# A change to a kernel

A Trainium2 kernel in raw Bass. Each change is traced through the code before it is run; then its result is given, and at the end why.

## The inputs

The reference program's inputs, by name, type and shape:

~~~text
x: float32 [625, 768]
src: int32 [20625]
dst: int32 [20625]
L0_gnn_W: float32 [768, 768]
L0_gnn_b: float32 [768]
L0_mix_W_qkv: float32 [768, 2304]
L0_mix_W_proj: float32 [768, 768]
L0_mix_b_proj: float32 [768]
L0_mix_proj_mat: float32 [266, 64]
L0_ffn_gate_w: float32 [768, 16]
L0_ffn_gate_b: float32 [16]
L0_ffn_fc1_w: float32 [16, 768, 1536]
L0_ffn_fc1_b: float32 [16, 1536]
L0_ffn_ln_w: float32 [16, 1536]
L0_ffn_ln_b: float32 [16, 1536]
L0_ffn_fc2_w: float32 [16, 1536, 768]
L0_ffn_fc2_b: float32 [16, 768]
~~~

## The kernel

This version passes the check below. Parts that the changes do not touch are left out, as marked.

~~~python
import math
from contextlib import ExitStack
import concourse.bass as bass
from concourse import mybir
F32 = mybir.dt.float32
F32R = mybir.dt.float32r
BF16 = mybir.dt.bfloat16
F16 = mybir.dt.float16
I32 = mybir.dt.int32
U32 = mybir.dt.uint32
ALU = mybir.AluOpType
ACT = mybir.ActivationFunctionType
AX = mybir.AxisListType
N, D = 625, 768
TP, NT = 125, 5
C = D // 128
EDGES = 20625
ET = EDGES // TP
HALF = 313
PACK = 4096
CHUNK, CHUNKS = 28, 5
LASTC = ET - CHUNK * CHUNKS
RING = 4
H, HD, M = 12, 64, 266
MC = 89
MP = 3 * MC
E, F = 16, 1536
FC = F // 128
LN_EPS, FEAT_EPS = 1e-5, 1e-4
NEG = -1e9
TOPK = 3
SLOTS = 128
BLOCKS = NT + (E - 1) + (N * TOPK - (E - 1)) // SLOTS
TW = BLOCKS + 2
ROUND = 12582912.0
EXPERT, LAST_OF, NEW_BEFORE, GROUP1, GROUP2 = range(5)
RMAX = bass.bass_isa.ReduceOp.max
TSPLIT = [(0, 320), (320, N)]
STG = 3
class Chain:
    def __init__(self, eng, sem, base=0):
        self.eng, self.sem, self.base, self.n = eng, sem, base, 0
    def __call__(self, ins):
        ins.then_inc(self.sem, 1)
        self.n += 1
        self.eng.wait_ge(self.sem, self.base + self.n)
def row(v):
    return v.rearrange("(a n) -> a n", a=1)
def rsqrt(dve, link, y, v, half, tmp):
    seed_i, v_i = y.bitcast(I32), v.bitcast(I32)
    link(dve.tensor_scalar(seed_i, v_i, 1, None, ALU.arith_shift_right))
    link(dve.tensor_scalar(seed_i, seed_i, -1.0, float(0x5F3759DF), ALU.mult, ALU.add))
    link(dve.tensor_scalar(half, v, -0.5, None, ALU.mult))
    for _ in range(3):
        link(dve.tensor_tensor(tmp, y, y, ALU.mult))
        link(dve.tensor_tensor(tmp, tmp, half, ALU.mult))
        link(dve.scalar_tensor_tensor(out=y, in0=tmp, scalar=1.5, in1=y, op0=ALU.add, op1=ALU.mult))
def gps_kernel(nc, x, src, dst, gnn_w, gnn_b, w_qkv, w_proj, b_proj, proj_mat, gate_w, gate_b,
               fc1_w, fc1_b, ln_w, ln_b, fc2_w, fc2_b, out, xn2_dram, table_dram):
    ctx = ExitStack()
    with ctx:
        base0 = (nc.sbuf_base + 31) // 32 * 32
        def at(name, offset, shape, dt=F32):
            return nc.alloc_sbuf_tensor_at(name, shape, dt, offset=base0 + offset)
        KB6 = F * 4
        w1hi = at("w1hi", 0, [128, C, F], F32R)
        w1lo = at("w1lo", 6 * KB6, [128, C, F], F32R)
        w2hi = at("w2hi", 12 * KB6, [128, FC, D], F32R)
        w2lo = at("w2lo", 18 * KB6, [128, FC, D], F32R)
        stage = at("stage", 24 * KB6, [128, STG, F])
        LOOP = 27 * KB6
        xg = at("xg", LOOP, [128, D])
# ... lines 73 to 78 left out
        SMALL = LOOP + 30720 + 3104
# ... lines 80 to 108 left out
        r0 = 119296
        def rt(name, shape, dt=F32):
            nonlocal r0
            size = 4 if dt != BF16 else 2
            t = at(name, r0, shape, dt)
            r0 += (math.prod(shape[1:]) * size + 31) // 32 * 32
            return t
# ... lines 116 to 143 left out
        s0 = SMALL
        def small(name, shape, dt=F32):
            nonlocal s0
            size = 2 if dt in (BF16, F16) else 4
            t = at(name, s0, shape, dt)
            s0 += (math.prod(shape[1:]) * size + 31) // 32 * 32
            return t
# ... lines 151 to 180 left out
        bank = [ctx.enter_context(nc.psum_tensor(f"bank{b}", [128, 512], F32)) for b in range(8)]
# ... lines 182 to 184 left out
        def sem(name):
            return ctx.enter_context(nc.semaphore(name))
        plan, uses, turn = {}, [0] * 8, 0
        def groups(keys, banks):
            nonlocal turn
            for key in keys:
                b = banks[turn % len(banks)]
                turn += 1
                uses[b] += 1
                plan[key] = (b, uses[b])
# ... lines 195 to 208 left out
        def q_groups(i):
            groups([("ddq", i, h) for h in range(H)], R8)
        def o_groups(i):
            for g in range(2):
                for h in range(6 * g, 6 * g + 6):
                    groups([("q1t", i, h)], R8)
                groups([("o", i, g)], R8)
# ... lines 216 to 226 left out
        def fill(pe, key):
            b, n = plan[key]
            if n > 1:
                pe.wait_ge(free[b], n - 1)
            return bank[b]
        def filled(last, key):
            last.then_inc(full[plan[key][0]], 1)
        def read(eng, key):
            b, n = plan[key]
            eng.wait_ge(full[b], n)
            return bank[b]
        def emptied(ins, key):
            ins.then_inc(free[plan[key][0]], 1)
        def sems(names):
            return [sem(n) for n in names.split()]
        ld_x, ld_idx, ld_bias, ld_qkv, ld_wg, ld_proj, ld_gate, ld_ln, ld_wp, ld_eb, ld_gb, ld_table = sems(
            "ld_x ld_idx ld_bias ld_qkv ld_wg ld_proj ld_gate ld_ln ld_wp ld_eb ld_gb ld_table")
        st_x1, st_xn2, st_pad, st_slot = sems("st_x1 st_xn2 st_pad st_slot")
        const_ok, route_const, sel_ok, dve_own, passed = sems("const_ok route_const sel_ok dve_own passed")
        xn_ok, x_biased, edges_ok, oh_free, oh_ready, adj_full, adj_read, unpacked, pk_free, adj_ok, deg_ok = sems(
            "xn_ok x_biased edges_ok oh_free oh_ready adj_full adj_read unpacked pk_free adj_ok deg_ok")
        xt_ok, vones_ok, sq_ok, sq_used, kmax_ok, kall_ok, kbias_ok, kexp_ok, k1_ok = sems(
            "xt_ok vones_ok sq_ok sq_used kmax_ok kall_ok kbias_ok kexp_ok k1_ok")
        qbias_ok, q1_ok, q1_free, q1t_used, ao_ok, bsplit_ok, bl_zero = sems("qbias_ok q1_ok q1_free q1t_used ao_ok bsplit_ok bl_zero")
        x1_ok, xn2_ok, pad_ok, sc_ok, ex_ok, member_ok, slots_ok, btab_ok = sems(
            "x1_ok xn2_ok pad_ok sc_ok ex_ok member_ok slots_ok btab_ok")
        ld_stage = [sem(f"ld_stage{s}") for s in range(STG)]
        w_hi, w_lo, w1_used, w2_used = sems("w_hi w_lo w1_used w2_used")
        gidx_ok, gathered, x_turned, xthi_ok, xtlo_ok = sems("gidx_ok gathered x_turned xthi_ok xtlo_ok")
        fc1_ok, gelu_ok, ln_own, ln_ok, h_turned, v_scaled, hthi_ok, htlo_ok = sems(
            "fc1_ok gelu_ok ln_own ln_ok h_turned v_scaled hthi_ok htlo_ok")
        fc2_ok, y_ok, sidx_ok, scattered = sems("fc2_ok y_ok sidx_ok scattered")
        def done(eng, key):
            b, n = plan[key]
            eng.wait_ge(full[b], n)
        def taken(eng, key):
            b, n = plan[key]
            eng.wait_ge(free[b], n)
        def turn_tokens(pe, name, rows, ready, per_tile):
            for kind, k in T8:
                ps = fill(pe, (name, kind, k))
                if kind == "c":
                    todo = [(k, i, i) for i in range(4)]
                else:
                    todo = [(c, 4, c - k) for c in range(k, min(C, k + 4))]
                for c, i, place in todo:
                    pe.wait_ge(ready, per_tile * (i + 1))
                    last = pe.transpose(ps[:, place * TP:(place + 1) * TP], rows[:, i, c::C], ident[0:TP, 0:TP])
                filled(last, (name, kind, k))
        def take_turned(act, name, to):
            for kind, k in T8:
                ps = read(act, (name, kind, k))
                if kind == "c":
                    ins = act.activation(to[:, k, 0:4 * TP], ps[:, 0:4 * TP], ACT.Copy)
                else:
                    n = min(C, k + 4) - k
                    ins = act.activation(to[:, k:k + n, 4 * TP:N],
                                         ps[:, 0:n * TP].rearrange("p (c t) -> p c t", t=TP), ACT.Copy)
                emptied(ins, (name, kind, k))
        def all_turned(eng, name):
            for kind, k in T8:
                taken(eng, (name, kind, k))
        def edge(plane, t):
            return ef[:, plane, bass.ds(t, 1)]
        def take_q1t(eng, i, h, copy):
            n = H * i + h
            ps = read(eng, ("q1t", i, h))
            if n >= 3:
                eng.wait_ge(q1t_used, n - 2)
            emptied(copy(q1t[:, n % 3, :, :], ps[0:MC, 0:3 * TP].rearrange("p (m t) -> p m t", m=3)), ("q1t", i, h))
        def target(parts, u):
            w1, w2, second = parts
            return w2[:, 2 * u:2 * u + 2, :].rearrange("p c n -> p (c n)") if second else w1[:, u, :]
        def split_hi(act, second, g, u):
            act.wait_ge(ld_stage[u % STG], 16 * (C // STG * g + u // STG + 1))
            act.activation(target((w1hi, w2hi, second), u), stage[:, u % STG, :], ACT.Copy).then_inc(w_hi, 1)
        def split_lo(dve, second, g, u):
            dve.wait_ge(w_hi, C * g + u + 1)
            dve.tensor_tensor(target((w1lo, w2lo, second), u), stage[:, u % STG, :],
                              target((w1hi, w2hi, second), u).bitcast(F32), ALU.subtract).then_inc(w_lo, 1)
        def entry(eng, r, j, top):
            return eng.value_load(btab[0:1, r, bass.ds(j, 1)], min_val=0, max_val=top)
        block = ctx.enter_context(nc.Block())
        @block.sync
        def _(sp):
            sp.dma_start(src_i[:, 0, :], src.rearrange("(p k) -> p k", p=TP)).then_inc(ld_idx, 16)
            sp.dma_start(src_i[:, 1, :], dst.rearrange("(p k) -> p k", p=TP)).then_inc(ld_idx, 16)
            sp.dma_start(xs[:, :, :], x.rearrange("(i p) d -> p i d", p=TP)).then_inc(ld_x, 16)
            sp.dma_start(bias2[:, 0, :], row(gnn_b).broadcast_to([TP, D])).then_inc(ld_bias, 16)
            sp.dma_start(bias2[:, 1, :], row(b_proj).broadcast_to([TP, D])).then_inc(ld_bias, 16)
            for m in range(3):
                rows = min(MC, M - MC * m)
                for half in range(2):
                    sp.dma_start(prow[0:rows, m, HD * half:HD * half + HD],
                                 proj_mat[MC * m:MC * m + rows, :]).then_inc(ld_proj, 16)
            sp.dma_start(wqkv[:, :, :], w_qkv.rearrange("(p c) n -> p c n", c=C)).then_inc(ld_qkv, 16)
            sp.dma_start(wg[:, :, :], gnn_w.rearrange("(p c) n -> p c n", c=C)).then_inc(ld_wg, 16)
            sp.dma_start(gatew[:, :, :], gate_w.rearrange("(p c) n -> p c n", c=C)).then_inc(ld_gate, 16)
            sp.dma_start(lnw[:, :, :], ln_w.rearrange("e (p c) -> p e c", c=FC)).then_inc(ld_ln, 16)
            sp.dma_start(lnb[:, :, :], ln_b.rearrange("e (p c) -> p e c", c=FC)).then_inc(ld_ln, 16)
            done(sp, ("gnn", NT - 1, 1))
            sp.dma_start(wp[:, :, :], w_proj.rearrange("(p c) n -> p c n", c=C)).then_inc(ld_wp, 16)
            sp.wait_ge(bl_zero, 1)
            for g in range(3):
                sp.dma_start(bl[32 * g:32 * g + E, 0:F], fc1_b).then_inc(ld_eb, 16)
                sp.dma_start(bl[32 * g:32 * g + E, F:F + D], fc2_b).then_inc(ld_eb, 16)
            fc1_units = fc1_w.rearrange("e (p c) n -> e p c n", c=C)
            fc2_units = fc2_w.rearrange("e (p c) n -> e p (c n)", c=FC)
            def load(second, e, g, units):
                for u in units:
                    sp.wait_ge(w_lo, C * g + u + 1)
                    of = fc2_units[bass.ds(e, 1), :, F * u:F * u + F] if second else fc1_units[bass.ds(e, 1), :, u, :]
                    sp.dma_start(stage[:, u % STG, :], of.rearrange("a p n -> (a p) n")).then_inc(ld_stage[u % STG], 16)
            load(False, 0, 0, range(C))
            load(True, 0, 1, range(STG))
            done(sp, ("o", NT - 1, 1))
            sp.dma_start(gateb[:, :], row(gate_b).broadcast_to([TP, E])).then_inc(ld_gb, 16)
            for i in range(NT):
                sp.wait_ge(x1_ok, i + 1)
                sp.dma_start(out[TP * i:TP * i + TP, :], xs[:, i, :]).then_inc(st_x1, 16)
                sp.wait_ge(xn2_ok, i + 1)
                sp.dma_start(xn2_dram[TP * i:TP * i + TP, :], xn2[:, i, :]).then_inc(st_xn2, 16)
            sp.wait_ge(pad_ok, 1)
            sp.dma_start(xn2_dram[N:N + 1, :], padrow[0:1, :]).then_inc(st_xn2, 16)
            sp.wait_ge(route_const, 2)
            sp.dma_start(table_dram.rearrange("(p w) a -> p w a", p=128), padt[:, :, :]).then_inc(st_pad, 16)
            sp.wait_ge(st_slot, 16 * 4 * NT)
            sp.dma_start(table[:, :, :], table_dram.rearrange("(p w) a -> p w a", p=128)).then_inc(ld_table, 16)
            load(True, 0, 1, range(STG, C))
            sp.wait_ge(btab_ok, 1)
            nb = sp.value_load(btab[0:1, LAST_OF, TW:TW + 1], min_val=NT + E - 1, max_val=BLOCKS)
            def load_second(j):
                with sp.If(entry(sp, NEW_BEFORE, j, 1)):
                    e = entry(sp, EXPERT, j - 1, E - 1)
                    load(True, e, entry(sp, GROUP2, e, 2 * E), range(C))
            with sp.Fori(1, nb) as j:
                load_second(j)
                with sp.If(entry(sp, LAST_OF, j, 1)):
                    e = entry(sp, EXPERT, j + 1, E - 1)
                    load(False, e, entry(sp, GROUP1, e, 2 * E), range(C))
            load_second(nb)
            sp.wait_ge(st_x1, 16 * NT)
        @block.gpsimd
        def _(pool):
# ... lines 371 to 399 left out
            pool.partition_all_reduce(kmax[0:TP, 1:2], kmax[0:TP, 0:1], TP, RMAX).then_inc(kall_ok, 1)
            done(pool, ("kv", H - 1))
            pool.memset(bl[:, :], 0.0).then_inc(bl_zero, 1)
            done(pool, ("o", NT - 1, 1))
            pool.iota(biota_i[:, :], [[1, TW]], base=0, channel_multiplier=0)
            pool.memset(padrow[0:1, :], 0.0).then_inc(pad_ok, 1)
            pool.iota(padt[:, :, 0], [[0, TW]], base=N, channel_multiplier=0)
            pool.memset(padt[:, :, 1], 0)
            pool.iota(pair[:, :, :, 0], [[0, 4], [TP, NT]], base=0, channel_multiplier=1).then_inc(route_const, 2)
            pool.wait_ge(slots_ok, 1)
            pool.wait_ge(st_pad, 16)
            for k in range(4):
                for i in range(NT):
                    pool.indirect_dma_start(
                        out=table_dram, out_offset=bass.IndirectOffsetOnAxis(ap=slot[:, k, i:i + 1], axis=0),
                        in_=pair[:, k, i, :], in_offset=None).then_inc(st_slot, 16)
            done(pool, ("cnt", 0))
            pool.wait_ge(btab_ok, 1)
            pool.memset(selw[:, :, :], 0.0).then_inc(sel_ok, 1)
            for g in range(3):
                pool.wait_ge(sel_ok, g + 1)
                pool.affine_select(out=selw[:, :, :], in_=selw[:, :, :], compare_op=ALU.not_equal, fill=1.0,
                                   base=-32 * g, pattern=[[-1, E], [0, 128]], channel_multiplier=1).then_inc(sel_ok, 1)
            pool.wait_ge(ld_table, 16)
            pool.wait_ge(st_xn2, 16 * (NT + 1))
            pool.wait_ge(st_x1, 16 * NT)
            taken(pool, ("pj", NT - 1, 1))
            def gather(b):
                pool.tensor_copy(gidx[:, 0:1], table[:, bass.ds(b, 1), 0]).then_inc(gidx_ok, 1)
                pool.wait_ge(gidx_ok, b + 1)
                pool.sem_inc(passed, 1)
                pool.indirect_dma_start(out=xg[:, :], out_offset=None, in_=xn2_dram,
                                        in_offset=bass.IndirectOffsetOnAxis(ap=gidx[:, 0:1], axis=0)).then_inc(gathered, 16)
            def scatter(j):
                pool.tensor_copy(sidx[:, :], table[:, bass.ds(j - 1, 1), :].rearrange("p w a -> p (w a)")).then_inc(sidx_ok, 1)
                pool.wait_ge(y_ok, j + 1)
                pool.sem_inc(passed, 1)
                pool.indirect_dma_start(out=out, out_offset=bass.IndirectOffsetOnAxis(ap=sidx[:, 0:1], axis=0),
                                        in_=ysb[:, :], in_offset=None, bounds_check=N - 1, oob_is_err=False,
                                        compute_op=ALU.add).then_inc(scattered, 16)
                pool.wait_ge(scattered, 16 * j)
            gather(0)
            for b in range(1, 3):
                pool.wait_ge(x_turned, b)
                pool.wait_ge(gathered, 16 * b)
                gather(b)
            nb = pool.value_load(btab[0:1, LAST_OF, TW:TW + 1], min_val=NT + E - 1, max_val=BLOCKS)
            with pool.Fori(1, nb) as j:
                pool.wait_ge(x_turned, j + 2)
                pool.wait_ge(gathered, 16 * j + 32)
                gather(j + 2)
                scatter(j)
            scatter(nb)
            pool.wait_ge(gathered, 16 * nb + 32)
        @block.vector
        def _(dve):
            link = Chain(dve, dve_own)
            dve.wait_ge(ld_idx, 32)
            dve.tensor_copy(ef[:, 0, :], src_i[:, 0, :])
            link(dve.tensor_copy(ef[:, 1, :], src_i[:, 1, :]))
            link(dve.tensor_scalar(ef[:, 2, :], ef[:, 1, :], float(HALF), None, ALU.is_ge))
            dve.scalar_tensor_tensor(out=ef[:, 3, :], in0=ef[:, 2, :], scalar=-float(HALF), in1=ef[:, 1, :],
                                     op0=ALU.mult, op1=ALU.add)
            link(dve.tensor_scalar(ef[:, 4, :], ef[:, 2, :], PACK - 1.0, 1.0, ALU.mult, ALU.add))
            dve.wait_ge(const_ok, 3)
            link(dve.tensor_copy(iota_n[:, :], iota_i[:, :]))
            def norm(rows, to, p, own):
                width = rows.shape[-1]
                step = 512 if width % 512 == 0 else 384
                parts = width // step
                for n in range(parts):
                    last = dve.bn_stats(st6[0:p, n, :], rows[:, n * step:(n + 1) * step])
                own(last)
                dve.sem_inc(passed, 1)
                own(dve.bn_aggr(mv[0:p, :], st6[0:p, 0:parts, :]))
                own(dve.tensor_scalar(rs[0:p, 0:1], mv[0:p, 1:2], LN_EPS, None, ALU.add))
                rsqrt(dve, own, rs[0:p, 3:4], rs[0:p, 0:1], rs[0:p, 1:2], rs[0:p, 2:3])
                return dve.tensor_scalar(to, rows, mv[0:p, 0:1], rs[0:p, 3:4], ALU.subtract, ALU.mult)
            dve.wait_ge(ld_x, 16)
            for i in range(NT):
                norm(xs[:, i, :], xn[:, i, :], TP, link).then_inc(xn_ok, 1)
            def unpack(c, step):
                lo, hi = adj[:, :, 0:HALF], adj[:, :, HALF:2 * HALF]
                if step == 0:
                    dve.wait_ge(adj_read, NT * c + NT)
                    dve.tensor_scalar(pkh[:, :, :], pk[:, :, :], 1.0 / PACK, -0.4375, ALU.mult, ALU.add).then_inc(unpacked, 1)
                elif step == 1:
                    dve.wait_ge(unpacked, 3 * c - 2)
                    dve.tensor_scalar(pkh[:, :, :], pkh[:, :, :], ROUND, ROUND, ALU.add, ALU.subtract).then_inc(unpacked, 1)
                elif step == 2:
                    dve.wait_ge(unpacked, 3 * c - 1)
                    dve.scalar_tensor_tensor(out=pk[:, :, :], in0=pkh[:, :, :], scalar=-float(PACK), in1=pk[:, :, :],
                                             op0=ALU.mult, op1=ALU.add).then_inc(unpacked, 1)
                elif step == 3:
                    dve.wait_ge(pk_free, 2 * c - 1)
# ... lines 495 to 498 left out
            def one_hots(c, tiles, before):
                for k in range(tiles):
                    t = CHUNK * c + k
                    dve.wait_ge(oh_free, t + 1)
                    dve.tensor_scalar(ohs[:, k % RING, :], iota_n[:, :], edge(0, t), None, ALU.is_equal)
                    dve.tensor_scalar(ohd[:, k % RING, 0:HALF], iota_n[:, 0:HALF], edge(3, t), edge(4, t),
                                      ALU.is_equal, ALU.mult).then_inc(oh_ready, 1)
                    if before and k >= 6 and k % 4 == 2 and k < 26:
                        unpack(c, (k - 6) // 4)
# ... lines 508 to 539 left out
            taken(dve, ("sqq", 0))
            dve.tensor_scalar(nbias[:, 2, :], nbias[:, 0, :], -1.0, kmax[0:TP, 1:2], ALU.mult, ALU.subtract).then_inc(kbias_ok, 1)
            ratio = 1.0 / math.sqrt(M)
            dve.wait_ge(x_biased, 2 * NT)
            for i in range(NT):
# ... lines 545 to 551 left out
                dve.memset(kfeat[:, i, :, M:MP], 0.0)
                dve.tensor_scalar(feat, feat, FEAT_EPS, ratio, ALU.add, ALU.mult).then_inc(k1_ok, 1)
            for h in range(H):
                ps = read(dve, ("kv", h))
                emptied(dve.tensor_copy(kv[:, h, :, :], ps[0:MC, 0:3 * (HD + 1)].rearrange("p (m d) -> p m d", m=3)), ("kv", h))
            def q_bias(i):
                for h in range(H):
                    ps = read(dve, ("ddq", i, h))
                    n = H * i + h
                    link(dve.tensor_reduce(nbias[:, 3, n:n + 1], ps[0:TP, 0:M], AX.X, ALU.max, negate=True))
                    dve.tensor_tensor(nbias[:, 3, n:n + 1], nbias[:, 3, n:n + 1], nbias[:, 1, n:n + 1],
                                      ALU.subtract).then_inc(qbias_ok, 1)
            def q_features(i):
                taken(dve, ("ddq", i, H - 1))
                feat = q1[i % 2][:, :, 0:M]
                dve.memset(q1[i % 2][:, :, M:MP], 0.0)
                dve.tensor_scalar(feat, feat, FEAT_EPS, ratio, ALU.add, ALU.mult).then_inc(q1_ok, 1)
            q_bias(0)
            q_features(0)
            for i in range(NT):
                if i + 1 < NT:
                    q_bias(i + 1)
                for h in range(H):
                    if h % 2:
                        take_q1t(dve, i, h, lambda o, a: dve.tensor_copy(o, a))
                    if h % 6 == 5:
# ... lines 578 to 581 left out
                        emptied(dve.tensor_tensor(
                            ao[:, i, 384 * g:384 * g + 384].rearrange("p (h d) -> p h d", h=6), sums[:, :, 0:HD],
                            rden[:, :].unsqueeze(2).broadcast_to([TP, 6, HD]), ALU.mult), ("o", i, g))
                if i + 1 < NT:
                    q_features(i + 1)
            dve.wait_ge(ld_eb, 96)
            link(dve.tensor_copy(bh[:, :], bl[:, :]))
            link(dve.tensor_tensor(bl2[:, :], bl[:, :], bh[:, :], ALU.subtract))
            dve.tensor_copy(bsplit[0:E, :], bl[0:E, :])
            dve.tensor_copy(bsplit[32:32 + E, :], bl2[32:32 + E, :])
            link(dve.tensor_copy(bh[64:64 + E, :], bl2[64:64 + E, :]))
            link(dve.tensor_tensor(bl[64:64 + E, :], bl2[64:64 + E, :], bh[64:64 + E, :], ALU.subtract))
            dve.tensor_copy(bsplit[64:64 + E, :], bl[64:64 + E, :]).then_inc(bsplit_ok, 1)
            dve.sem_inc(w_lo, STG)
            for u in range(C):
                split_lo(dve, False, 0, u)
            for i in range(NT):
                for s in range(2):
                    ps = read(dve, ("pj", i, s))
                    part = xs[:, i, 384 * s:384 * s + 384]
                    last = dve.tensor_tensor(part, ps[0:TP, 0:384], part, ALU.add)
                    emptied(last, ("pj", i, s))
                taken(dve, ("pj", i, 1))
                dve.sem_inc(x1_ok, 1)
                norm(xs[:, i, :], xn2[:, i, :], TP, link).then_inc(xn2_ok, 1)
            ps = read(dve, ("gate", 0))
            dve.wait_ge(ld_gb, 16)
            link(dve.tensor_tensor(sc[:, :, :], ps[0:TP, 0:NT * E].rearrange("p (i e) -> p i e", e=E),
                                   gateb[:, :].unsqueeze(1).broadcast_to([TP, NT, E]), ALU.add))
            dve.sem_inc(free[plan[("gate", 0)][0]], 1)
            link(dve.memset(sc[:, :, 0:1], NEG))
            link(dve.tensor_reduce(mx[:, :], sc[:, :, :], AX.X, ALU.max))
            dve.tensor_tensor(sc[:, :, :], sc[:, :, :], mx[:, :].unsqueeze(2).broadcast_to([TP, NT, E]),
                              ALU.subtract).then_inc(sc_ok, 1)
            dve.wait_ge(ex_ok, 1)
            link(dve.tensor_reduce(mx[:, :], sc[:, :, :], AX.X, ALU.add))
            link(dve.reciprocal(mx[:, :], mx[:, :]))
            link(dve.tensor_tensor(pr[:, :, :], sc[:, :, :], mx[:, :].unsqueeze(2).broadcast_to([TP, NT, E]), ALU.mult))
            mine = pr[:, :, :].unsqueeze(3).broadcast_to([TP, NT, E, E])
            other = pr[:, :, :].unsqueeze(2).broadcast_to([TP, NT, E, E])
# ... lines 622 to 650 left out
            for k in range(TOPK):
                dve.scalar_tensor_tensor(out=pick[:, 0, :, :], in0=rank[:, :, :], scalar=float(k), in1=pos[:, :, :],
                                         op0=ALU.is_equal, op1=ALU.mult)
                link(dve.scalar_tensor_tensor(out=pick[:, 1, :, :], in0=rank[:, :, :], scalar=float(k), in1=comb[:, :, :],
                                              op0=ALU.is_equal, op1=ALU.mult))
                dve.tensor_reduce(slotf[:, k, :], pick[:, 0, :, :], AX.X, ALU.add)
                link(dve.tensor_reduce(wcol[:, k, :], pick[:, 1, :, :], AX.X, ALU.add))
# ... lines 658 to 663 left out
            link(dve.tensor_reduce(bsum[:, :], bcmp[:, :, :], AX.X, ALU.add))
            dve.tensor_scalar(btab[:, EXPERT, 0:TW], bsum[:, :], -1.0, None, ALU.add)
            dve.tensor_tensor(btab[:, LAST_OF, 0:TW - 1], bsum[:, 1:TW], bsum[:, 0:TW - 1], ALU.subtract)
            dve.memset(btab[:, NEW_BEFORE, 0:2], 0)
            dve.tensor_tensor(btab[:, NEW_BEFORE, 2:TW], bsum[:, 1:TW - 1], bsum[:, 0:TW - 2], ALU.subtract)
            dve.tensor_tensor(btab[:, LAST_OF, TW:TW + 1], base[:, E - 1:E], nblk[:, E - 1:E], ALU.add)
            dve.memset(single[:, E - 1:E], 0.0)
            link(dve.tensor_scalar(single[:, 0:E - 1], nblk[:, 0:E - 1], 1.0, None, ALU.is_equal))
            dve.memset(btab[:, GROUP1, 0:1], 0)
            link(dve.scalar_tensor_tensor(out=btab[:, GROUP1, 1:E], in0=biota[:, 1:E], scalar=2.0, in1=single[:, 0:E - 1],
                                          op0=ALU.mult, op1=ALU.subtract))
            link(dve.tensor_scalar(single[:, :], single[:, :], 1.0, None, ALU.add))
            dve.scalar_tensor_tensor(out=btab[:, GROUP2, 0:E], in0=biota[:, 0:E], scalar=2.0, in1=single[:, :],
                                     op0=ALU.mult, op1=ALU.add).then_inc(btab_ok, 1)
            STEPS = 15
            def hidden_parts(j, e):
                dve.wait_ge(h_turned, j)
                for c in range(FC):
                    last = dve.tensor_scalar(hid[:, 128 * c:128 * c + 128], tr_ps[c // 4][:, 128 * (c % 4):128 * (c % 4) + 128],
                                             lnw[:, bass.ds(e, 1), c], lnb[:, bass.ds(e, 1), c], ALU.mult, ALU.add)
                last.then_inc(v_scaled, 1)
                dve.wait_ge(hthi_ok, j)
                dve.tensor_tensor(htlo[:, :, :].rearrange("p c t -> p (c t)"), hid[:, :],
                                  hthi[:, :, :].rearrange("p c t -> p (c t)").bitcast(F32), ALU.subtract).then_inc(htlo_ok, 1)
            def normalise(j):
                dve.wait_ge(gelu_ok, 3 * j + 3)
                norm(hid[:, :], hid[:, :], 128, Chain(dve, ln_own, STEPS * j)).then_inc(ln_ok, 1)
            def x_low(b):
                dve.wait_ge(xthi_ok, b + 1)
                dve.tensor_tensor(xtlo[:, 0:4, :].rearrange("p c t -> p (c t)"), tr_ps[0][:, :],
                                  xthi[:, 0:4, :].rearrange("p c t -> p (c t)").bitcast(F32), ALU.subtract)
                dve.tensor_tensor(xtlo[:, 4:6, :].rearrange("p c t -> p (c t)"), tr_ps[1][:, 0:256],
                                  xthi[:, 4:6, :].rearrange("p c t -> p (c t)").bitcast(F32), ALU.subtract).then_inc(xtlo_ok, 1)
            def split_second(j):
                with dve.If(entry(dve, NEW_BEFORE, j, 1)):
                    g = entry(dve, GROUP2, entry(dve, EXPERT, j - 1, E - 1), 2 * E)
                    for u in range(C):
                        split_lo(dve, True, g, u)
            x_low(0)
            for u in range(C):
                split_lo(dve, True, 1, u)
            normalise(0)
            x_low(1)
            dve.wait_ge(ld_ln, 32)
            dve.wait_ge(btab_ok, 1)
            nb = dve.value_load(btab[0:1, LAST_OF, TW:TW + 1], min_val=NT + E - 1, max_val=BLOCKS)
            with dve.Fori(1, nb) as j:
                hidden_parts(j, entry(dve, EXPERT, j - 1, E - 1))
                split_second(j)
                normalise(j)
                x_low(j + 1)
                with dve.If(entry(dve, LAST_OF, j, 1)):
                    g = entry(dve, GROUP1, entry(dve, EXPERT, j + 1, E - 1), 2 * E)
                    for u in range(C):
                        split_lo(dve, False, g, u)
            hidden_parts(nb, E - 1)
            split_second(nb)
        @block.scalar
        def _(act):
            ps = read(act, ("pt", 0))
            emptied(act.activation(projt[:, :], ps[:, 0:M], ACT.Copy), ("pt", 0))
            take_turned(act, "xt", xnt)
            def counts(c):
                act.wait_ge(adj_full, c + 1)
                act.wait_ge(pk_free, 2 * c + 1)
                for b in range(NT):
                    act.activation(pk[:, b, :], bank[b][0:TP, 0:HALF], ACT.Copy).then_inc(adj_read, 1)
            counts(0)
            with act.Fori(1, CHUNKS) as c:
                counts(c)
            counts(CHUNKS)
# ... lines 735 to 766 left out
            def q_exp(i):
                if i >= 1:
                    done(act, ("kv", H - 1))
                if i >= 2:
                    act.wait_ge(q1_free, i - 1)
                for h in range(H):
                    n = H * i + h
                    ps = read(act, ("ddq", i, h))
                    act.wait_ge(qbias_ok, n + 1)
                    emptied(act.activation(q1[i % 2][:, h, 0:M], ps[0:TP, 0:M], ACT.Exp, bias=nbias[:, 3, n:n + 1]), ("ddq", i, h))
# ... lines 777 to 782 left out
            take_turned(act, "at", aot)
            act.wait_ge(bsplit_ok, 1)
            for u in range(C):
                split_hi(act, False, 0, u)
# ... lines 787 to 789 left out
            def hidden_high(j):
                act.wait_ge(v_scaled, j)
                act.activation(hthi[:, :, :].rearrange("p c t -> p (c t)"), hid[:, :], ACT.Copy).then_inc(hthi_ok, 1)
            def gelu(j):
                for n in range(3):
                    act.wait_ge(fc1_ok, 3 * j + n + 1)
                    act.activation(hid[:, 512 * n:512 * n + 512], hid_ps[n][:, :], ACT.Gelu).then_inc(gelu_ok, 1)
            def x_high(b):
                act.wait_ge(x_turned, b + 1)
                act.activation(xthi[:, 0:4, :].rearrange("p c t -> p (c t)"), tr_ps[0][:, :], ACT.Copy)
                act.activation(xthi[:, 4:6, :].rearrange("p c t -> p (c t)"), tr_ps[1][:, 0:256], ACT.Copy).then_inc(xthi_ok, 1)
            def weigh(j):
                act.wait_ge(fc2_ok, j)
                act.wait_ge(sidx_ok, j)
                act.activation(ysb[:, 0:384], y_ps[0][:, 0:384], ACT.Copy, scale=sidx[:, 1:2].bitcast(F32))
                act.activation(ysb[:, 384:768], y_ps[1][:, 0:384], ACT.Copy, scale=sidx[:, 1:2].bitcast(F32)).then_inc(y_ok, 1)
            act.sem_inc(y_ok, 1)
            x_high(0)
            act.wait_ge(btab_ok, 1)
            act.wait_ge(st_xn2, 16 * (NT + 1))
            act.wait_ge(st_pad, 16)
            for u in range(C):
                split_hi(act, True, 1, u)
            gelu(0)
            x_high(1)
            nb = act.value_load(btab[0:1, LAST_OF, TW:TW + 1], min_val=NT + E - 1, max_val=BLOCKS)
            def split_second(j):
                with act.If(entry(act, NEW_BEFORE, j, 1)):
                    g = entry(act, GROUP2, entry(act, EXPERT, j - 1, E - 1), 2 * E)
                    for u in range(C):
                        act.wait_ge(w2_used, C * j + u + 1)
                        split_hi(act, True, g, u)
            with act.Fori(1, nb) as j:
                hidden_high(j)
                split_second(j)
                act.wait_ge(htlo_ok, j)
                gelu(j)
                x_high(j + 1)
                with act.If(entry(act, LAST_OF, j, 1)):
                    g = entry(act, GROUP1, entry(act, EXPERT, j + 1, E - 1), 2 * E)
                    for u in range(C):
                        act.wait_ge(w1_used, C * j + u + 1)
                        split_hi(act, False, g, u)
                weigh(j)
            hidden_high(nb)
            split_second(nb)
            weigh(nb)
        @block.tensor
        def _(pe):
            pe.wait_ge(const_ok, 3)
            pe.wait_ge(ld_proj, 96)
            ps = fill(pe, ("pt", 0))
            for m in range(3):
                rows = min(MC, M - MC * m)
                last = pe.transpose(ps[:, MC * m:MC * m + rows], prow[0:rows, m, :], ident[0:rows, 0:rows])
            filled(last, ("pt", 0))
            turn_tokens(pe, "xt", xn, xn_ok, 1)
            pe.sem_inc(oh_free, RING)
            pe.sem_inc(adj_read, NT)
            def count(c, tiles):
                for k in range(tiles):
# ... lines 851 to 876 left out
            def rows_times(name, xt_, w, first):
                for i in range(NT):
                    for s in range(2):
                        ps = fill(pe, (name, i, s))
                        for c in range(C):
                            last = pe.matmul(ps[0:TP, 0:384], xt_[:, c, TP * i:TP * i + TP],
                                             w[:, c, first + 384 * s:first + 384 * s + 384], start=c == 0, stop=c == C - 1)
                        filled(last, (name, i, s))
# ... lines 885 to 908 left out
            def project(name, of, i, h):
                ps = fill(pe, (name, i, h))
                r = HD * (h % 2)
                filled(pe.matmul(ps[0:TP, 0:M], of[r:r + HD, h // 2, TP * i:TP * i + TP], projt[r:r + HD, :],
                                 start=True, stop=True), (name, i, h))
# ... lines 914 to 937 left out
            def q_project(i):
                for h in range(H):
                    project("ddq", qt, i, h)
            def turn_q(i, h):
                ps = fill(pe, ("q1t", i, h))
                for m in range(3):
                    last = pe.transpose(ps[0:MC, TP * m:TP * m + TP], q1[i % 2][:, h, MC * m:MC * m + MC], ident[0:TP, 0:TP])
                filled(last, ("q1t", i, h))
                if h == H - 1:
                    done(pe, ("q1t", i, h))
                    pe.sem_inc(q1_free, 1)
# ... lines 949 to 996 left out
            for i in range(NT):
                for b in range(i + 1):
                    last = pe.matmul(ps[0:TP, E * i:E * i + E], (prefix if b == i else onesb)[:, 0:TP], member[:, b, :],
                                     start=b == 0, stop=b == i)
            filled(last, ("pos", 0))
            def turn_x(b):
                pe.wait_ge(gathered, 16 * b + 16)
                for c in range(C):
                    last = pe.transpose(tr_ps[c // 4][:, 128 * (c % 4):128 * (c % 4) + 128], xg[:, c::C], ident[:, :])
                last.then_inc(x_turned, 1)
            def turn_h(j):
                pe.wait_ge(ln_ok, j)
                for c in range(FC):
                    last = pe.transpose(tr_ps[c // 4][:, 128 * (c % 4):128 * (c % 4) + 128], hid[:, c::FC], ident[:, :])
                last.then_inc(h_turned, 1)
            def bias(ps, e, a, b):
                return pe.matmul(ps, selw[:, bass.ds(e, 1), :].rearrange("p a t -> p (a t)"), bsplit[:, a:b],
                                 start=False, stop=True)
            def fc1(j, e, g):
                pe.wait_ge(xtlo_ok, j + 1)
                for c in range(C):
                    pe.wait_ge(w_lo, STG + C * g + c + 1)
                    for k, (a, w) in enumerate(((xthi, w1hi), (xthi, w1lo), (xtlo, w1hi))):
                        for n in range(3):
                            last = pe.matmul(hid_ps[n][:, :], a[:, c, :], w[:, c, 512 * n:512 * n + 512],
                                             start=c == 0 and k == 0, stop=False)
                    last.then_inc(w1_used, 1)
                for n in range(3):
                    bias(hid_ps[n][:, :], e, 512 * n, 512 * n + 512).then_inc(fc1_ok, 1)
            def fc2(j, e, g):
                pe.wait_ge(htlo_ok, j)
                for c in range(FC):
                    if c % 2 == 0:
                        pe.wait_ge(w_lo, STG + C * g + c // 2 + 1)
                    for k, (a, w) in enumerate(((hthi, w2hi), (hthi, w2lo), (htlo, w2hi))):
                        for s in range(2):
                            last = pe.matmul(y_ps[s][:, 0:384], a[:, c, :], w[:, c, 384 * s:384 * s + 384],
                                             start=c == 0 and k == 0, stop=False)
                    if c % 2:
                        last.then_inc(w2_used, 1)
                bias(y_ps[0][:, 0:384], e, F, F + 384)
                bias(y_ps[1][:, 0:384], e, F + 384, F + D).then_inc(fc2_ok, 1)
            pe.sem_inc(w2_used, 2 * C)
            for b in range(8):
                pe.wait_ge(free[b], uses[b])
# ... lines 1042 to 1045 left out
            pe.wait_ge(btab_ok, 1)
            nb = pe.value_load(btab[0:1, LAST_OF, TW:TW + 1], min_val=NT + E - 1, max_val=BLOCKS)
            with pe.Fori(1, nb) as j:
                e_before = entry(pe, EXPERT, j - 1, E - 1)
                e = entry(pe, EXPERT, j, E - 1)
                g1, g2 = entry(pe, GROUP1, e, 2 * E), entry(pe, GROUP2, e_before, 2 * E)
                pe.wait_ge(xtlo_ok, j + 1)
                turn_h(j)
# ... lines 1054 to 1057 left out
                fc2(j, e_before, g2)
            pe.wait_ge(xtlo_ok, nb + 1)
            turn_h(nb)
            pe.wait_ge(y_ok, nb)
            fc2(nb, E - 1, 2 * E - 1)
_INS = ["x", "src", "dst", "L0_gnn_W", "L0_gnn_b", "L0_mix_W_qkv", "L0_mix_W_proj", "L0_mix_b_proj",
        "L0_mix_proj_mat", "L0_ffn_gate_w", "L0_ffn_gate_b", "L0_ffn_fc1_w", "L0_ffn_fc1_b", "L0_ffn_ln_w",
        "L0_ffn_ln_b", "L0_ffn_fc2_w", "L0_ffn_fc2_b"]
def kernel(**inputs):
# ... lines 1067 to 1071 left out
    for name in _INS:
        a = np.ascontiguousarray(inputs[name])
        arrays[f"in_{name}"] = a
        args.append(nc.dram_tensor(f"in_{name}", a.shape, mybir.dt.from_np(a.dtype), kind="ExternalInput").ap())
    out = nc.dram_tensor("out", (N, D), F32, kind="ExternalOutput").ap()
    xn2_dram = nc.dram_tensor("xn2_dram", (N + 1, D), F32, kind="Internal").ap()
    table_dram = nc.dram_tensor("table_dram", (128 * TW, 2), I32, kind="Internal").ap()
# ... lines 1079 to 1082 left out
~~~

## The check

Each version is built for the chip and then run in the instruction-level simulator with its race detector on. The run must end, and the outputs must be finite and agree with the reference within bounds. A version can fail by a data race, a semaphore race, a deadlock, NaN or inf, wrong values, a read of memory that it has not written, or a refusal by the build. The simulator fills memory that was never written with NaN and refuses most reads of bytes that still belong to an earlier tile. The race detector takes semaphore waits and drains, with what follows from them, as order. Queue order serves between TensorE's matmuls and transposes, except in the row-tile case below; on another engine it does not order a compute instruction's write after an earlier compute instruction's read, whatever the distance. It also counts as data races, when nothing orders them, two engines on one PSUM bank and 32-partition quadrant, reads included; two matmuls from different row tiles of one tiling mode into one bank and quadrant; and two Pool instructions in which different Q7 cores both read or both write the same 16 partitions, the cores being counted from each operand's start partition. A wait on an engine's compute instruction covers its earlier compute instructions. Most reads of SBUF or PSUM bytes last written under another tensor's name are refused, padding included.

## Change 1, to the kernel above

~~~diff
--- before.py
+++ after.py
@@ -37,6 +37,8 @@
 RMAX = bass.bass_isa.ReduceOp.max
 TSPLIT = [(0, 320), (320, N)]
 STG = 3
+ON_POOL = STG - 1
+EARLY = 4
 class Chain:
     def __init__(self, eng, sem, base=0):
         self.eng, self.sem, self.base, self.n = eng, sem, base, 0
@@ -52,8 +54,11 @@
     link(dve.tensor_scalar(seed_i, seed_i, -1.0, float(0x5F3759DF), ALU.mult, ALU.add))
     link(dve.tensor_scalar(half, v, -0.5, None, ALU.mult))
     for _ in range(3):
-        link(dve.tensor_tensor(tmp, y, y, ALU.mult))
-        link(dve.tensor_tensor(tmp, tmp, half, ALU.mult))
+        if v.shape[-1] == 1:
+            link(dve.scalar_tensor_tensor(out=tmp, in0=y, scalar=half, in1=y, op0=ALU.mult, op1=ALU.mult))
+        else:
+            link(dve.tensor_tensor(tmp, y, y, ALU.mult))
+            link(dve.tensor_tensor(tmp, tmp, half, ALU.mult))
         link(dve.scalar_tensor_tensor(out=y, in0=tmp, scalar=1.5, in1=y, op0=ALU.add, op1=ALU.mult))
 def gps_kernel(nc, x, src, dst, gnn_w, gnn_b, w_qkv, w_proj, b_proj, proj_mat, gate_w, gate_b,
                fc1_w, fc1_b, ln_w, ln_b, fc2_w, fc2_b, out, xn2_dram, table_dram):
@@ -251,7 +256,8 @@
         x1_ok, xn2_ok, pad_ok, sc_ok, ex_ok, member_ok, slots_ok, btab_ok = sems(
             "x1_ok xn2_ok pad_ok sc_ok ex_ok member_ok slots_ok btab_ok")
         ld_stage = [sem(f"ld_stage{s}") for s in range(STG)]
-        w_hi, w_lo, w1_used, w2_used = sems("w_hi w_lo w1_used w2_used")
+        w_hi, w1_used, w2_used = sems("w_hi w1_used w2_used")
+        w_lo = [sem(f"w_lo{s}") for s in range(STG)]
         gidx_ok, gathered, x_turned, xthi_ok, xtlo_ok = sems("gidx_ok gathered x_turned xthi_ok xtlo_ok")
         fc1_ok, gelu_ok, ln_own, ln_ok, h_turned, v_scaled, hthi_ok, htlo_ok = sems(
             "fc1_ok gelu_ok ln_own ln_ok h_turned v_scaled hthi_ok htlo_ok")
@@ -300,12 +306,22 @@
         def split_hi(act, second, g, u):
             act.wait_ge(ld_stage[u % STG], 16 * (C // STG * g + u // STG + 1))
             act.activation(target((w1hi, w2hi, second), u), stage[:, u % STG, :], ACT.Copy).then_inc(w_hi, 1)
-        def split_lo(dve, second, g, u):
-            dve.wait_ge(w_hi, C * g + u + 1)
-            dve.tensor_tensor(target((w1lo, w2lo, second), u), stage[:, u % STG, :],
-                              target((w1hi, w2hi, second), u).bitcast(F32), ALU.subtract).then_inc(w_lo, 1)
+        def split_lo(eng, second, g, units):
+            for u in units:
+                if (u % STG == ON_POOL) == (eng.engine == mybir.EngineType.Pool):
+                    eng.wait_ge(w_hi, C * g + u + 1)
+                    eng.tensor_tensor(target((w1lo, w2lo, second), u), stage[:, u % STG, :],
+                                      target((w1hi, w2hi, second), u).bitcast(F32), ALU.subtract).then_inc(w_lo[u % STG], 1)
+        def wait_split(pe, g, u):
+            pe.wait_ge(w_lo[u % STG], C // STG * g + u // STG + 2)
         def entry(eng, r, j, top):
             return eng.value_load(btab[0:1, r, bass.ds(j, 1)], min_val=0, max_val=top)
+        def low_first(eng, j, units):
+            with eng.If(entry(eng, LAST_OF, j, 1)):
+                split_lo(eng, False, entry(eng, GROUP1, entry(eng, EXPERT, j + 1, E - 1), 2 * E), units)
+        def low_second(eng, j, units):
+            with eng.If(entry(eng, NEW_BEFORE, j, 1)):
+                split_lo(eng, True, entry(eng, GROUP2, entry(eng, EXPERT, j - 1, E - 1), 2 * E), units)
         block = ctx.enter_context(nc.Block())
         @block.sync
         def _(sp):
@@ -334,7 +350,7 @@
             fc2_units = fc2_w.rearrange("e (p c) n -> e p (c n)", c=FC)
             def load(second, e, g, units):
                 for u in units:
-                    sp.wait_ge(w_lo, C * g + u + 1)
+                    sp.wait_ge(w_lo[u % STG], C // STG * g + u // STG + 1)
                     of = fc2_units[bass.ds(e, 1), :, F * u:F * u + F] if second else fc1_units[bass.ds(e, 1), :, u, :]
                     sp.dma_start(stage[:, u % STG, :], of.rearrange("a p n -> (a p) n")).then_inc(ld_stage[u % STG], 16)
             load(False, 0, 0, range(C))
@@ -413,6 +429,9 @@
                     pool.indirect_dma_start(
                         out=table_dram, out_offset=bass.IndirectOffsetOnAxis(ap=slot[:, k, i:i + 1], axis=0),
                         in_=pair[:, k, i, :], in_offset=None).then_inc(st_slot, 16)
+            pool.wait_ge(bsplit_ok, 1)
+            pool.sem_inc(w_lo[ON_POOL], 1)
+            split_lo(pool, False, 0, range(C))
             done(pool, ("cnt", 0))
             pool.wait_ge(btab_ok, 1)
             pool.memset(selw[:, :, :], 0.0).then_inc(sel_ok, 1)
@@ -444,11 +463,17 @@
                 pool.wait_ge(gathered, 16 * b)
                 gather(b)
             nb = pool.value_load(btab[0:1, LAST_OF, TW:TW + 1], min_val=NT + E - 1, max_val=BLOCKS)
+            split_lo(pool, True, 1, range(C))
             with pool.Fori(1, nb) as j:
+                low_second(pool, j, range(EARLY, C))
+                low_first(pool, j, range(EARLY))
                 pool.wait_ge(x_turned, j + 2)
                 pool.wait_ge(gathered, 16 * j + 32)
                 gather(j + 2)
+                low_first(pool, j, range(EARLY, C))
+                low_second(pool, j + 1, range(EARLY))
                 scatter(j)
+            low_second(pool, nb, range(EARLY, C))
             scatter(nb)
             pool.wait_ge(gathered, 16 * nb + 32)
         @block.vector
@@ -592,9 +617,10 @@
             link(dve.tensor_copy(bh[64:64 + E, :], bl2[64:64 + E, :]))
             link(dve.tensor_tensor(bl[64:64 + E, :], bl2[64:64 + E, :], bh[64:64 + E, :], ALU.subtract))
             dve.tensor_copy(bsplit[64:64 + E, :], bl[64:64 + E, :]).then_inc(bsplit_ok, 1)
-            dve.sem_inc(w_lo, STG)
-            for u in range(C):
-                split_lo(dve, False, 0, u)
+            for s in range(STG):
+                if s != ON_POOL:
+                    dve.sem_inc(w_lo[s], 1)
+            split_lo(dve, False, 0, range(C))
             for i in range(NT):
                 for s in range(2):
                     ps = read(dve, ("pj", i, s))
@@ -675,7 +701,7 @@
             link(dve.tensor_scalar(single[:, :], single[:, :], 1.0, None, ALU.add))
             dve.scalar_tensor_tensor(out=btab[:, GROUP2, 0:E], in0=biota[:, 0:E], scalar=2.0, in1=single[:, :],
                                      op0=ALU.mult, op1=ALU.add).then_inc(btab_ok, 1)
-            STEPS = 15
+            STEPS = 12
             def hidden_parts(j, e):
                 dve.wait_ge(h_turned, j)
                 for c in range(FC):
@@ -694,14 +720,8 @@
                                   xthi[:, 0:4, :].rearrange("p c t -> p (c t)").bitcast(F32), ALU.subtract)
                 dve.tensor_tensor(xtlo[:, 4:6, :].rearrange("p c t -> p (c t)"), tr_ps[1][:, 0:256],
                                   xthi[:, 4:6, :].rearrange("p c t -> p (c t)").bitcast(F32), ALU.subtract).then_inc(xtlo_ok, 1)
-            def split_second(j):
-                with dve.If(entry(dve, NEW_BEFORE, j, 1)):
-                    g = entry(dve, GROUP2, entry(dve, EXPERT, j - 1, E - 1), 2 * E)
-                    for u in range(C):
-                        split_lo(dve, True, g, u)
             x_low(0)
-            for u in range(C):
-                split_lo(dve, True, 1, u)
+            split_lo(dve, True, 1, range(C))
             normalise(0)
             x_low(1)
             dve.wait_ge(ld_ln, 32)
@@ -709,15 +729,14 @@
             nb = dve.value_load(btab[0:1, LAST_OF, TW:TW + 1], min_val=NT + E - 1, max_val=BLOCKS)
             with dve.Fori(1, nb) as j:
                 hidden_parts(j, entry(dve, EXPERT, j - 1, E - 1))
-                split_second(j)
+                low_second(dve, j, range(EARLY, C))
+                low_first(dve, j, range(EARLY))
                 normalise(j)
                 x_low(j + 1)
-                with dve.If(entry(dve, LAST_OF, j, 1)):
-                    g = entry(dve, GROUP1, entry(dve, EXPERT, j + 1, E - 1), 2 * E)
-                    for u in range(C):
-                        split_lo(dve, False, g, u)
+                low_first(dve, j, range(EARLY, C))
+                low_second(dve, j + 1, range(EARLY))
             hidden_parts(nb, E - 1)
-            split_second(nb)
+            low_second(dve, nb, range(EARLY, C))
         @block.scalar
         def _(act):
             ps = read(act, ("pt", 0))
@@ -813,26 +832,30 @@
             gelu(0)
             x_high(1)
             nb = act.value_load(btab[0:1, LAST_OF, TW:TW + 1], min_val=NT + E - 1, max_val=BLOCKS)
-            def split_second(j):
+            def high_second(j, units):
                 with act.If(entry(act, NEW_BEFORE, j, 1)):
                     g = entry(act, GROUP2, entry(act, EXPERT, j - 1, E - 1), 2 * E)
-                    for u in range(C):
+                    for u in units:
                         act.wait_ge(w2_used, C * j + u + 1)
                         split_hi(act, True, g, u)
+            def high_first(j, units):
+                with act.If(entry(act, LAST_OF, j, 1)):
+                    g = entry(act, GROUP1, entry(act, EXPERT, j + 1, E - 1), 2 * E)
+                    for u in units:
+                        act.wait_ge(w1_used, C * j + u + 1)
+                        split_hi(act, False, g, u)
             with act.Fori(1, nb) as j:
                 hidden_high(j)
-                split_second(j)
+                high_second(j, range(EARLY, C))
+                high_first(j, range(EARLY))
                 act.wait_ge(htlo_ok, j)
                 gelu(j)
                 x_high(j + 1)
-                with act.If(entry(act, LAST_OF, j, 1)):
-                    g = entry(act, GROUP1, entry(act, EXPERT, j + 1, E - 1), 2 * E)
-                    for u in range(C):
-                        act.wait_ge(w1_used, C * j + u + 1)
-                        split_hi(act, False, g, u)
+                high_first(j, range(EARLY, C))
+                high_second(j + 1, range(EARLY))
                 weigh(j)
             hidden_high(nb)
-            split_second(nb)
+            high_second(nb, range(EARLY, C))
             weigh(nb)
         @block.tensor
         def _(pe):
@@ -1015,7 +1038,7 @@
             def fc1(j, e, g):
                 pe.wait_ge(xtlo_ok, j + 1)
                 for c in range(C):
-                    pe.wait_ge(w_lo, STG + C * g + c + 1)
+                    wait_split(pe, g, c)
                     for k, (a, w) in enumerate(((xthi, w1hi), (xthi, w1lo), (xtlo, w1hi))):
                         for n in range(3):
                             last = pe.matmul(hid_ps[n][:, :], a[:, c, :], w[:, c, 512 * n:512 * n + 512],
@@ -1027,7 +1050,7 @@
                 pe.wait_ge(htlo_ok, j)
                 for c in range(FC):
                     if c % 2 == 0:
-                        pe.wait_ge(w_lo, STG + C * g + c // 2 + 1)
+                        wait_split(pe, g, c // 2)
                     for k, (a, w) in enumerate(((hthi, w2hi), (hthi, w2lo), (htlo, w2hi))):
                         for s in range(2):
                             last = pe.matmul(y_ps[s][:, 0:384], a[:, c, :], w[:, c, 384 * s:384 * s + 384],
~~~

### Trace

**Step 1. Hunks in order.**
- Constants `ON_POOL = 2`, `EARLY = 4`.
- `rsqrt`: for `[P, 1]` operands, two multiplies become one `scalar_tensor_tensor` with a pointer scalar. It touches `rs` and the Chain counts.
- `w_lo` becomes three semaphores, one per stage slot.
- `split_lo` takes an engine and units: Pool does u%3==2, DVE the rest. `wait_split`, `low_first` and `low_second` are new.
- SP `load`: waits on `w_lo[u % STG]`.
- Pool, after the `st_slot` DMAs: waits for `bsplit_ok`, does `sem_inc(w_lo[2], 1)`, then the first split of group 0.
- Pool: split of group 1 and loop splits around `gather` and `scatter`.
- DVE: seeds `w_lo[0]` and `w_lo[1]`; split of group 0.
- `STEPS` 15 to 12.
- DVE loop splits cut at unit 4.
- ACT loop splits cut at unit 4.
- PE: `fc1` and `fc2` call `wait_split`.

**Step 2. Does the shorter rsqrt keep `STEPS` right?** In `norm` the own-calls are the last `bn_stats`, `bn_aggr`, and the epsilon add: 3. `rsqrt` has 3 links before its loop, then 2 per iteration over 3 iterations: 9. The sum is 12; before it was 3+3+9 = 15. `Chain(dve, ln_own, STEPS * j)` therefore starts at 0, 12, 24, matching the increments. The final `tensor_scalar` is not linked in either version. The fused value is (y·half)·y, mathematically the old y·y·half. Its scalar `half` was written three links earlier for iteration 1, and every link waits on its own semaphore, so the read is ordered. A `[P, 1]` SBUF scalar is legal on VectorE, and all operands start at partition 0. This closes on the wait in `Chain.__call__`.

**Step 3. Arithmetic of the slot semaphores.** C//STG = 2. Each slot is seeded with 1. `load` waits for 2g + u//3 + 1. At g=0: u=0,1,2 need 1 and u=3,4,5 need 2, that is, the first split of the same slot. At g=1, u=0 needs 3: seed plus two splits. For PE, `wait_split` needs 2g + u//3 + 2: for g=0, u=0 the value 2, after one split; for g=31, u=5 the value 65 = 1 + 64. The thresholds agree with the production counts. Each semaphore has one incrementing engine, DVE for slots 0 and 1 and Pool for slot 2. What remains is when the seed arrives.

**Step 4. When is the seed of slot 2 given?** The seed lines are now
`for s in range(STG): if s != ON_POOL: dve.sem_inc(w_lo[s], 1)` on DVE, and `pool.sem_inc(w_lo[ON_POOL], 1)` on Pool. The Pool order before that line is: `iota` and `memset` of the table constants with `route_const` += 2, `pool.wait_ge(slots_ok, 1)`, `pool.wait_ge(st_pad, 16)`, twenty indirect DMAs, `pool.wait_ge(bsplit_ok, 1)`, then the seed. So Pool must get `st_pad` at 16 before `w_lo[2]` can leave 0.

**Step 5. Who raises `st_pad`?** The printed line is on SP: `sp.dma_start(table_dram.rearrange(...), padt[:, :, :]).then_inc(st_pad, 16)`. The SP order before it is: bias loads `ld_eb`, `load(False, 0, 0, range(C))`, `load(True, 0, 1, range(STG))`, `done(sp, ("o", NT - 1, 1))`, the gate bias load, the x1 and xn2 stores, the pad row, then the `st_pad` DMA.
Run `load(False, 0, 0, range(6))`:
- u=0: waits `w_lo[0] >= 1`. DVE seeds it. DMA goes to slot 0.
- u=1: waits `w_lo[1] >= 1`. DVE seeds it. DMA goes to slot 1.
- u=2: waits `w_lo[2] >= 1`. The value is 0; the only printed increments are Pool's seed and Pool's `split_lo`, both after the wait for `st_pad`.

SP stops at u=2. `st_pad` stays 0. Pool stops at `wait_ge(st_pad, 16)` at the latest. That is a closed cycle of two engines: SP waits for Pool's seed, Pool waits for SP's later DMA.

**Step 6. Could another line open the cycle?** The left-out Pool lines 371 to 399 precede this block and are unchanged; no edit there seeds the new list `w_lo`, and no other hunk does. In the old code DVE did `dve.sem_inc(w_lo, STG)` right after `bsplit_ok`, with no dependency on Pool or on the pad store, so all three first loads could go. That independence went for slot 2.

**Step 7. A second route to the same stop.** Pool also waits for `slots_ok`. DVE, after its seeds, runs units 0, 1, 3, 4 of group 0. u=0 needs `w_hi >= 1` and u=1 needs 2; both come from ACT. u=3 needs `w_hi >= 4`. ACT's third `split_hi` waits `ld_stage[2]` >= 16*(0+0+1) = 16, which the blocked SP load would raise. ACT stops with `w_hi` at 2, and DVE stops at u=3, before the `pj` reads, `norm` and the computation of `slotf`. The line that raises `slots_ok` is left out, but the slots it announces rest on the printed `slotf`, which DVE never reaches. The first cycle does not need this one.

**Step 8. Loop order, briefly.** For trip j, SP loads second(j) units 0–5, then first(j) 0–5, then second(j+1). ACT, DVE and Pool process second(j) 4–5, first(j) 0–3, first(j) 4–5, second(j+1) 0–3: the same sequence. ACT at `high_second(j+1)`, u=0 waits `w2_used >= 6j+7`; the preset 12 plus 6(j-1) from earlier fc2 calls plus one unit of fc2(j) gives exactly 6j+7, so overwriting waits for the use. These counts close, though that part is not reached.

**Step 9. Legality of the Pool split.** Its `tensor_tensor` reads `stage` and the high part and writes the low part, all in SBUF from partition 0, so no PSUM is touched and each core keeps to its own 16 partitions. Engine identity selects units by `eng.engine`. `w_hi` is waited for first. The two extra semaphores fit the 256 that the Trainium skill overview gives. No refusal by the build follows from the printed lines.

**Step 10. Weighing.** Before the stop, the changed instructions that run are the rsqrt pairs, linked by waits, and DVE's first two splits, which wait on `w_hi`. Neither gives a race or a wrong value. The stop holds on every schedule, since each engine takes its waits in program order: SP at unit 2 needs `w_lo[2]`, and Pool needs `st_pad` before giving it. The forecast is a run that never ends.

Verdict before the run: it deadlocks (chance of passing: 2 in 100).

### Result

The version deadlocked.

~~~text
DeadlockException: Deadlock detected!
simulate(): machine quiescent with 56 timeline(s) still parked — deadlock:
  core 0 I-177: parked on SemWait { wait: SyncWait { sync_type: semaphore, id: 180, ant_name: Some("w_lo2"), wait_mode: sem_ge_imm, wait_value: Some(1), wait_reg: None }, receive_overhead_ns: 0 }
  core 0 I-2515: parked on SemWait { wait: SyncWait { sync_type: semaphore, id: 175, ant_name: Some("w_hi"), wait_mode: sem_ge_imm, wait_value: Some(4), wait_reg: None }, receive_overhead_ns: 7 }
  core 0 I-3977: parked on SemWait { wait: SyncWait { sync_type: semaphore, id: 174, ant_name: Some("ld_stage2"), wait_mode: sem_ge_imm, wait_value: Some(16), wait_reg: None }, receive_overhead_ns: 8 }
[cut]
~~~

## Trying a fix

Steps 4, 5 and 7 found this: `w_lo2` >= 1 is SP's unit 2, `w_hi` >= 4 DVE's unit 3, `ld_stage2` >= 16 ACT's unit 2; the rest is cut. Seeding alone would fail: units 2 and 5 also gate SP's loads before `st_pad`, so all three lines must move.

~~~diff
--- before.py
+++ after.py
@@ -423,4 +423,7 @@
             pool.memset(padt[:, :, 1], 0)
             pool.iota(pair[:, :, :, 0], [[0, 4], [TP, NT]], base=0, channel_multiplier=1).then_inc(route_const, 2)
+            pool.wait_ge(bsplit_ok, 1)
+            pool.sem_inc(w_lo[ON_POOL], 1)
+            split_lo(pool, False, 0, range(C))
             pool.wait_ge(slots_ok, 1)
             pool.wait_ge(st_pad, 16)
@@ -430,7 +433,4 @@
                         out=table_dram, out_offset=bass.IndirectOffsetOnAxis(ap=slot[:, k, i:i + 1], axis=0),
                         in_=pair[:, k, i, :], in_offset=None).then_inc(st_slot, 16)
-            pool.wait_ge(bsplit_ok, 1)
-            pool.sem_inc(w_lo[ON_POOL], 1)
-            split_lo(pool, False, 0, range(C))
             done(pool, ("cnt", 0))
             pool.wait_ge(btab_ok, 1)
~~~

Pool now seeds slot 2 and splits units 2 and 5 before it waits for `slots_ok` or `st_pad`, so SP's waits for 1, 2 and 3 on `w_lo[2]` can be met. Pool has already raised `pad_ok` and `route_const`. The counts are unchanged. The risk is a fault hidden by the stop: the group 1 split after `gather(2)`, whose PE lines are partly left out, or a race in the loop. The printed counts there close, so a pass is likely. Chance of passing: 80 in 100.

The patched version passed the check.

The run confirms that the cycle is gone and that the later group 1 and loop splits pass; the patched version was not run on a chip. The patch cures the fault, and Pool keeps its share. The twenty indirect DMAs now come after Pool's two group 0 splits. "All three lines must move" is too strong: DVE could give the seed, and it is the splits of units 2 and 5 that have to come before the wait for `st_pad`. They have to come before the wait for `slots_ok` too: on its way to `slotf` DVE waits for `ld_gb`, which SP issues only after the loads that need these splits. The line that raises `slots_ok` is left out, so this second part rests on its coming after `slotf`.

## Why change 1 failed

The deciding rule comes from the code: each engine's stream passes its waits in program order. Before the change, DVE gave all three permits and made every group 0 split, with no wait for `slots_ok` or `st_pad` ahead of them. The Trainium skill's "Debugging Trainium Hangs" lists an unsatisfiable set of semaphore waits as a cause of hangs, so a chip would hang too.

The trace in hindsight. Step 5 decided it.

Step 2 is false in "written three links earlier for iteration 1": `half` is written by the link immediately before the first fused operation. The wait still orders it.

Step 6 is false in "with no dependency on Pool": DVE first waits for `ld_eb` at 96, and SP issues those DMAs only after Pool's `bl_zero`. The seed did not depend on Pool's later waits or on the pad store.

Step 6's "no other hunk does" holds for slot 2 alone: the DVE hunk seeds slots 0 and 1 of the list.

Step 7 left the source of `slots_ok` to left-out lines. Its second route is absent from the patched version, and the loop order of step 8 passed there.

Step 10's list of the changed instructions that run is incomplete: DVE's two seeds and SP's waits on `w_lo[0]` and `w_lo[1]` also run before the stop.

To carry over. When an initial semaphore permit, or the work that renews it, moves to another engine, list every wait ahead of it on that engine, and check that none needs an action that its consumer issues only after taking the permit.
